# A change to a kernel

A Trainium2 kernel in raw Bass. Each change is traced through the code before it is run; then its result is given, and at the end why.

## The inputs

From the reference program:

~~~python
kernel_name = 'mk_vit_tower_d1_tok_img768_r4_a4e7ed'
~~~

The reference program's inputs, by name, type and shape:

~~~text
x: float32 [16, 3, 64, 64]
L0_tok_W0: float32 [64, 48]
L0_tok_b0: float32 [64]
L0_tok_W1: float32 [64, 192]
L0_tok_b1: float32 [64]
L0_tok_W2: float32 [64, 768]
L0_tok_b2: float32 [64]
L0_tok_Wf: float32 [192, 192]
L0_tok_bf: float32 [192]
L0_tok_idx0: int32 [4096]
L0_tok_idx1: int32 [1024]
L0_tok_idx2: int32 [256]
L0_attn_w_qkv: float32 [192, 576]
L0_attn_w_out: float32 [192, 192]
L0_attn_b_out: float32 [192]
L0_attn_ln_g: float32 [192]
L0_attn_ln_b: float32 [192]
L0_ffn_Wr: float32 [16, 192]
L0_ffn_W1: float32 [16, 192, 768]
L0_ffn_b1: float32 [16, 768]
L0_ffn_W2: float32 [16, 768, 192]
L0_ffn_b2: float32 [16, 192]
~~~

## The kernel

This version passes the check below. Parts that the changes do not touch are left out, as marked.

~~~python
import concourse.bass as bass
from concourse import mybir
from contextlib import ExitStack
def vit_tower(nc, x0, x1, x2, w0t, w1t, w2t, b012, wft, bf, idx0, idx1, idx2, w_qkv, w_out, b_out, ln_g, ln_b,
              wrt, ew1, eb1, ew2, eb2, c_ident, c_tri, c_interp1, c_interp2, c_iota, out):
    fp32, bf16, i32 = mybir.dt.float32, mybir.dt.bfloat16, mybir.dt.int32
    ALU, ACT, AX = mybir.AluOpType, mybir.ActivationFunctionType, mybir.AxisListType
    ds = bass.ds
    P = 128
    B, T, E = out.shape
    TT = T // P
    NT = B * TT
    GP = 16
    C0, C1, C2 = (a.shape[1] // B for a in (x0, x1, x2))
    T1, T2 = idx1.shape[0] // GP, idx2.shape[0] // GP
    EM = w0t.shape[1]
    KH = E // 2
    HD, HEADS = 16, E // 16
# ... lines 19 to 24 stand in the diff
    KM = KS + NPART
    X0, X1, X2 = GP * C0, GP * C1, GP * C2
    QC = 2 * E // P
    STAGE = (slice(0, 2), slice(2, QC))
    RUNS = {0: ((0, 0, P), (1, 0, E - P), (1, E - P, P)), 1: ((2, 0, P),)}
    NX1, NX2 = X1 // KH, X2 // P
    G1, B2 = GP // NX1, P // T2
    assert X0 + T2 + T1 == P
    NE, _, FF = ew1.shape
    FC = FF // P
# ... lines 35 to 45 left out
    KR, HC = E - P, FC // 2
    w1c_d = nc.dram_tensor("up_rest", (NE, P, FF // 2), fp32).ap()
# ... lines 48 to 51 left out
    with ctx:
        def sb(name, shape, dt=fp32):
            return ctx.enter_context(nc.sbuf_tensor(name, shape, dt))
# ... lines 55 to 82 left out
        lng_b = sb("lng_b", [P, E])
        lnb_b = sb("lnb_b", [P, E])
# ... lines 85 to 87 left out
        n_shared, n_pixels = 17800, 5840
        shared = sb("shared", [P, n_shared])
        pixels = sb("pixels", [P, n_pixels])
        def carve(memory, size):
# ... lines 92 to 113 left out
        g1 = carve(pixels, n_pixels)([T1, GP, B * C1])
        hrow = carve(pixels, n_pixels)([P, B, E])
        xs0 = sb("xs0", [P, TT, GP, C0])
        hr = sb("hr", [P, NT, E])
        st1 = sb("st1", [P, TT, 6])
        mv1 = sb("mv1", [P, TT, 2])
# ... lines 120 to 126 stand in the diff
        qs = [early([KM, HEADS, T], bf16) for p in range(2)]
        ks = [early([KM, HEADS, T], bf16) for p in range(2)]
        v = [sb(f"v{p}", [P, TT, HEADS, 2 * HD]) for p in range(2)]
        negmax = sb("negmax", [P, TT, HEADS])
        nmr = sb("nmr", [P, 2, TT, HH])
        nm = sb("nm", [P, 2, TT, NPART, HH], bf16)
        nmT = sb("nmT", [NPART * HH, 2, T], bf16)
        pT = early([P, HEADS, 2 * T])
# ... lines 135 to 140 stand in the diff
        x1Ts = under_qs([KH, B, NX1, T1])
        w2f = sb("w2f", [P, NX2, E])
        oT = sb("oT", [P, G, T])
        rden = sb("rden", [P, TT, HEADS])
        on = sb("on", [P, TT, HEADS, HD])
        onT = sb("onT", [KH, 2 * T])
        yb = sb("yb", [P, TT, E])
        st2 = sb("st2", [P, TT, 6])
        mv2 = sb("mv2", [P, TT, 2])
        rs2 = sb("rs2", [P, TT])
        var2 = sb("var2", [P, TT])
        yn = sb("yn", [P, TT, E])
        yg = sb("yg", [P, TT, E])
        yl = sb("yl", [P, TT, E])
        st3 = sb("st3", [P, TT, 6])
        mv3 = sb("mv3", [P, TT, 2])
        rs3 = sb("rs3", [P, TT])
        var3 = sb("var3", [P, TT])
        xrow = sb("xrow", [P, NT, E])
        x2T = sb("x2T", [KH, 2 * T])
        lg = sb("lg", [P, NT, NE])
        x2c = sb("x2c", [P, TT, E])
# ... lines 163 to 222 left out
        BK = ps("BK", [P, 8, 512])
        S, ST, M0, M1 = BK[:, 0:HU, :], BK[:, HU:2 * HU, :], BK[:, 6, :], BK[:, 7, :]
        H = [[BK[:, 2 * p + c // HC, c % HC * P:(c % HC + 1) * P] for c in range(FC)] for p in range(2)]
        XT = [BK[:, 4 + p, :] for p in range(2)]
        Y = [BK[:, 6 + p, 0:E] for p in range(2)]
        names = ("ld_const ld_idx0 ld_idx1 ld_idx2 ga0 ga1 ga2 dve_init pool_init ld_pad pool_xs "
                 "pe_xT pe_h pe_x1T pe_q pe_k pe_v pe_s pe_nmT pe_st pe_pv "
# ... lines 230 to 236 stand in the diff
                 "out_done st_w1c ld_b1 pe_b1 dve_b1 r_hot").split()
        s = {n: sem(n) for n in names}
# ... lines 239 to 262 stand in the diff
            if not (isinstance(count, int) and count <= 0):
# ... lines 264 to 270 stand in the diff
                return e, new
            def first(t, e, new):
                w = t % NW
                wait_prev(sp, s["m_s1"], t - NW + 1)
                sp.dma_start(w1a[w][:, :], ew1[ds(e, 1), 0:P, :].rearrange("a k f -> (a k) f"), cond=new) \
# ... lines 276 to 379 left out
        def moe_vector(dve):
            done = [0]
# ... lines 382 to 529 left out
        def _(sp):
# ... lines 531 to 533 left out
            consts = [
# ... lines 535 to 545 left out
                (bout_b[:, :], b_out.partition_broadcast(P)), (lng_b[:, :], ln_g.partition_broadcast(P)),
                (lnb_b[:, :], ln_b.partition_broadcast(P)),
            ]
            for dst, src in consts:
                sp.dma_start(dst, src).then_inc(s["ld_const"], 16)
# ... lines 551 to 565 stand in the diff
                        sp.dma_start(ks[p][at * HD:(at + 1) * HD, :, :],
                                     src[part].rearrange("(d h) t -> d h t", d=HD)).then_inc(s[f"ld_qk{p}"], 16)
                    return
                at = 0
                for nq in range(NPART, 0, -1):
# ... lines 571 to 585 stand in the diff
            sp.dma_start(g1_d.rearrange("(p c) n -> p c n", p=P), g1r[:, :, :]).then_inc(s["st_g1"], 16)
            sp.wait_ge(s["st_g2"], 16)
            sp.wait_ge(s["st_g1"], 16)
            sp.dma_start(g1[:, :, :], g1_d.rearrange("(t g) n -> t g n", g=GP)).then_inc(s["ld_g1"], 16)
            rows = g2_d.rearrange("(t g) (b c) -> b t g c", g=GP, c=C2)
            for b in range(B):
                at = b % B2 * T2
                sp.dma_start(x2r[at:at + T2, b // B2, :].rearrange("t (g c) -> t g c", c=C2), rows[b]) \
                    .then_inc(s["ld_x2"], 16)
            sp.wait_ge(s["act_o2"], 1)
            sp.dma_start(o2_d.rearrange("(k q) e -> q k e", q=P), o2s[:, :, :]).then_inc(s["st_o2"], 16)
# ... lines 597 to 606 stand in the diff
            sp.dma_start(rows[:, :, E:2 * P], xrow[:, :, P:E]).then_inc(s["st_x2"], 16)
            moe_loads(sp)
        @block.tensor
        def _(pe):
# ... lines 611 to 614 left out
            def fold():
# ... lines 616 to 620 left out
                transpose(flat[0:EM, X2 + X1:X2 + X1 + X0], w0s[:, :], X0).then_inc(s["pe_wT"], 1)
                pe.wait_ge(s["act_wT"], 1)
# ... lines 623 to 648 left out
            def level1():
# ... lines 650 to 658 left out
                for b in range(B):
# ... lines 660 to 662 left out
                    if b % 2:
                        last.then_inc(s["pe_o1"], 1)
                pe.wait_ge(s["act_o1"], B // 2)
                pe.wait_ge(s["dve_wf"], 2)
                pe.wait_ge(s["ld_o2"], 16)
            def f_xT(n):
                for c in range(TT):
                    last = transpose(M0[0:X0, c * P:(c + 1) * P], xs0[:, c, :, :].rearrange("p g c -> p (g c)"), P)
                last.then_inc(s["pe_xT"], 1)
            def f_h(n):
                pe.wait_ge(s["act_xT"], n + 1)
                for c in range(TT):
                    last = nc.tensor.matmul(M0[:, c * E:(c + 1) * E], hl[:, c * P:(c + 1) * P],
                                            hrow[:, ds(n, 1), :].rearrange("p a e -> p (a e)"), start=True, stop=True)
                last.then_inc(s["pe_h"], 1)
            def f_x1T(n):
                pe.wait_ge(s["dve_x1"], n + 1)
                for c in range(2):
                    for t in range(TT):
# ... lines 682 to 699 stand in the diff
                if u == 0:
                    pe.wait_ge(s[f"ld_qk{p}"], N_QK * half(i, p) + N_QK)
                wait_prev(pe, s["dve_max"], U * i + u)
                for t in range(TT):
                    for a in range(HU):
# ... lines 705 to 708 left out
            def a_nmT(i, v):
                pe.wait_ge(s["pool_nm"], 2 * i + v + 1)
                for t in range(TT):
                    last = nc.tensor.matmul(M1[0:NPART * HH, t * P:(t + 1) * P],
                                            nm[:, v, t, :, :].rearrange("p a h -> p (a h)"), ident16[:, :],
# ... lines 714 to 722 stand in the diff
                        last = nc.tensor.matmul(ST[:, a, t * T:(t + 1) * T], ks[p][:, h, t * P:(t + 1) * P],
                                                qs[p][:, h, :], start=True, stop=True)
                last.then_inc(s["pe_st"], 1)
# ... lines 726 to 732 stand in the diff
                                                pT[:, GU * g + a, t * T:(t + 1) * T],
                                                start=(t == 0), stop=(t == TT - 1))
                last.then_inc(s["pe_pv"], 1)
            def b_oT(j, t):
                if t == 0:
                    pe.wait_ge(s["act_oT"], G * j + G)
                else:
                    pe.wait_ge(s["dve_on"], TT * j + t)
                for g in range(G):
                    last = transpose(M1[:, g * P:(g + 1) * P], oT[:, g, t * P:(t + 1) * P], P)
                last.then_inc(s["pe_oT"], 1)
            def b_onT(j):
                pe.wait_ge(s["dve_on"], TT * j + TT)
# ... lines 746 to 751 left out
            def b_y(j):
                pe.wait_ge(s["act_onT"], j + 1)
# ... lines 754 to 759 left out
            def b_x2T(j):
                pe.wait_ge(s["dve_x2"], j + 1)
                for c in range(2):
                    for t in range(TT):
                        last = transpose(M1[0:KH, (c * TT + t) * P:(c * TT + t + 1) * P],
                                         x2c[:, t, c * KH:(c + 1) * KH], P)
                last.then_inc(s["pe_x2T"], 1)
            def b_lg(j):
# ... lines 768 to 854 stand in the diff
            act.wait_ge(s["ld_const"], n_const)
            def copies():
                act.wait_ge(s["pe_wT"], 1)
                nc.scalar.activation(wT[:, :], BK[0:EM, 0:2, :].rearrange("p b n -> p (b n)")[:, 0:X2 + X1 + X0],
                                     ACT.Copy).then_inc(s["act_wT"], 1)
                act.wait_ge(s["pe_wf"], 1)
                nc.scalar.activation(w2f[:, :, :].rearrange("p (b c) e -> p b c e", c=2),
                                     BK[:, 2:5, 0:2 * E].rearrange("p b (c e) -> p b c e", e=E), ACT.Copy)
                nc.scalar.activation(w1f[:, :, :], BK[0:KH, 5, 0:2 * E].rearrange("p (c e) -> p c e", e=E), ACT.Copy) \
                    .then_inc(s["act_wf"], 1)
                act.wait_ge(s["pe_x2T_"], 1)
                nc.scalar.activation(x2Ts[:, :, :, :].rearrange("p k c t -> p (k c t)"),
                                     BK[:, 0:3, :].rearrange("p b n -> p (b n)"), ACT.Copy).then_inc(s["act_x2T_"], 1)
                act.wait_ge(s["pe_o2"], 1)
                nc.scalar.activation(o2s[:, :, :], BK[:, 7, 0:2 * E].rearrange("p (k e) -> p k e", e=E), ACT.Copy) \
                    .then_inc(s["act_o2"], 1)
                act.wait_ge(s["pe_x1T_"], 1)
                nc.scalar.activation(x1Ts[:, :, :, :].rearrange("p b c t -> p (b c t)"),
                                     BK[0:KH, 0:4, :].rearrange("p b n -> p (b n)"), ACT.Copy).then_inc(s["act_x1T_"], 1)
                for b in range(B // 2):
                    act.wait_ge(s["pe_o1"], b + 1)
                    nc.scalar.activation(hrow[P - T1:P, 2 * b:2 * b + 2, :],
                                         BK[P - T1:P, b, 0:2 * E].rearrange("p (k e) -> p k e", e=E), ACT.Copy) \
                        .then_inc(s["act_o1"], 1)
            def f_xT(n):
# ... lines 880 to 894 stand in the diff
            def f_qk2(n, which, ready, done):
                act.wait_ge(ready, n + 1)
                c = STAGE[which]
                nc.scalar.activation(qk[:, 1, c, :], qkr[:, c, :], ACT.Copy).then_inc(done, 1)
            def f_v(n, p):
                act.wait_ge(s["pe_v"], n + 1)
                wait_prev(act, s["pe_pv"], G * (n - 1))
# ... lines 902 to 914 stand in the diff
                act.wait_ge(s["pe_pv"], G * i + u + 1)
                if u == 0:
                    wait_prev(act, s["pe_oT"], TT * i)
                nc.scalar.activation(oT[:, u, :], M1[:, 0:T], ACT.Copy).then_inc(s["act_oT"], 1)
            def b_onT(j):
                act.wait_ge(s["pe_onT"], j + 1)
                wait_prev(act, s["pe_yat"], j)
                nc.scalar.activation(onT[:, :], M1[0:KH, :], ACT.Copy).then_inc(s["act_onT"], 1)
            def b_x2T(j):
# ... lines 924 to 964 stand in the diff
            nc.vector.memset(ones[:, :], 1.0).then_inc(s["dve_init"], 1)
            for p in range(2):
                nc.vector.memset(v[p][:, :, :, :], 1.0)
                nc.vector.memset(ks[p][KS:KM, :, :], 1.0)
# ... lines 969 to 973 left out
            last.then_inc(s["dve_b"], 1)
# ... lines 975 to 977 left out
            dve.wait_ge(s["pe_wf"], 1)
            nc.vector.tensor_tensor(hbias[:, :], BK[:, 6, E:2 * E], bf_b[:, :], ALU.add)
            nc.vector.tensor_copy(w0f[:, :], BK[0:X0, 6, 0:E]).then_inc(s["dve_wf"], 1)
            dve.wait_ge(s["ld_g1"], 16)
            nc.vector.tensor_copy(g1t[:, :, :].rearrange("t b (g c) -> t b g c", c=C1),
                                  g1[:, :, :].rearrange("t g (b c) -> t b g c", c=C1)).then_inc(s["dve_g1"], 1)
# ... lines 984 to 1001 left out
            def f_h(n):
                dve.wait_ge(s["pe_h"], n + 1)
                dst = hr[:, ds(TT * n, TT), :]
                nc.vector.tensor_tensor(dst, M0[:, 0:TT * E].rearrange("p (t e) -> p t e", e=E),
                                        hbias[:, :].unsqueeze(1).to_broadcast([P, TT, E]), ALU.add) \
                    .then_inc(s["dve_h"], 1)
            def f_hst(n):
                apart(dve)
                dve.wait_ge(s["dve_h"], n + 1)
                wait_prev(dve, s["pool_rs1"], n)
                norm_stats(lambda t: hr[:, ds(TT * n + t, 1), :].rearrange("p a e -> p (a e)"),
                           st1, mv1, s["dve_st1"], s["dve_mv1"], n)
            def f_x1(n):
                dve.wait_ge(s["pool_rs1"], n + 1)
                wait_prev(dve, s["pe_x1T"], n)
                normalize(lambda t: xn1[:, t, :], lambda t: hr[:, ds(TT * n + t, 1), :].rearrange("p a e -> p (a e)"),
                          mv1, rs1).then_inc(s["dve_x1"], 1)
            def f_qk(n, which, ready, done):
                dve.wait_ge(ready, n + 1)
                c = STAGE[which]
                part = qk[:, 0, c, :]
                nc.vector.scalar_tensor_tensor(qkr[:, c, :], M0[:, 0:part.shape[1] * T].rearrange("p (c t) -> p c t", t=T),
                                               1.0, part, ALU.mult, ALU.subtract).then_inc(done, 1)
            def a_max(i, u):
                dve.wait_ge(s["pe_s"], U * i + u + 1)
                if u == 0:
                    wait_prev(dve, s["pool_nm"], 2 * i)
                nc.vector.tensor_reduce(negmax[:, :, HU * u:HU * u + HU].rearrange("p t h -> p h t"),
                                        S[:, :, :].rearrange("p a (t k) -> p a t k", t=TT), AX.X, ALU.max,
                                        negate=True).then_inc(s["dve_max"], 1)
            def b_on(j, t):
# ... lines 1033 to 1041 left out
            def b_yb(j):
                dve.wait_ge(s["pe_yat"], j + 1)
                nc.vector.tensor_tensor(yb[:, :, :], M1[:, 0:TT * E].rearrange("p (t e) -> p t e", e=E),
                                        bout_b[:, :].unsqueeze(1).to_broadcast([P, TT, E]), ALU.add) \
                    .then_inc(s["dve_yb"], 1)
            def b_yst(j):
                apart(dve)
                dve.wait_ge(s["dve_yb"], j + 1)
                norm_stats(lambda t: yb[:, t, :], st2, mv2, s["dve_st2"], s["dve_mv2"], j)
            def b_yn(j):
                dve.wait_ge(s["pool_rs2"], j + 1)
                wait_prev(dve, s["pool_h2"], j)
                normalize(lambda t: yn[:, t, :], lambda t: yb[:, t, :], mv2, rs2).then_inc(s["dve_yn"], 1)
            def b_stats(j):
                apart(dve)
                dve.wait_ge(s["pool_h2"], j + 1)
                wait_prev(dve, s["pool_rs3"], j)
                norm_stats(lambda t: hr[:, ds(TT * j + t, 1), :].rearrange("p a e -> p (a e)"),
                           st3, mv3, s["dve_st3"], s["dve_mv3"], j)
            def b_x2(j):
                dve.wait_ge(s["pool_rs3"], j + 1)
                wait_prev(dve, s["pool_r"], j)
                wait_prev(dve, s["pe_x2T"], j)
                normalize(lambda t: x2c[:, t, :], lambda t: hr[:, ds(TT * j + t, 1), :].rearrange("p a e -> p (a e)"),
# ... lines 1066 to 1109 stand in the diff
            nc.gpsimd.memset(mhalf[:, :], -0.5)
            nc.gpsimd.memset(epsc[:, :], EPS)
            nc.gpsimd.memset(padrow[:, :], 0.0).then_inc(s["pool_init"], 1)
# ... lines 1113 to 1134 left out
            def f_xs(n):
                wait_prev(pool, s["pe_xT"], n)
                nc.gpsimd.tensor_copy(xs0[:, :, :, :].rearrange("p t g c -> p (t g) c"),
                                      g0[:, :, :, ds(n * C0, C0)].rearrange("p t g c -> p (t g) c")) \
                    .then_inc(s["pool_xs"], 1)
            def rsqrt(rs, mv, var, ready, free, added, done, n):
                pool.wait_ge(ready, n + 1)
                wait_prev(pool, free, n)
                nc.gpsimd.tensor_tensor(var[:, :], mv[:, :, 1], epsc[:, :], ALU.add).then_inc(added, 1)
                pool.wait_ge(added, n + 1)
                nc.gpsimd.tensor_tensor(rs[:, :], var[:, :], mhalf[:, :], ALU.pow).then_inc(done, 1)
            def f_qk3(n, which, ready, done):
                pool.wait_ge(ready, n + 1)
                c = STAGE[which]
                nc.gpsimd.tensor_tensor(qk[:, 2, c, :], qkr[:, c, :], qk[:, 1, c, :], ALU.subtract).then_inc(done, 1)
            def a_nm(i, v):
                pool.wait_ge(s["dve_max"], U * i + 2 * v + 2)
# ... lines 1152 to 1154 left out
                nc.gpsimd.tensor_tensor(nm[:, v, :, 0, :], m, one, ALU.mult).then_inc(s["pool_nmp"], 1)
                pool.wait_ge(s["pool_nmp"], at + 1)
                nc.gpsimd.tensor_tensor(rest, m, nm[:, v, :, 0, :], ALU.subtract).then_inc(s["pool_nmp"], 1)
                pool.wait_ge(s["pool_nmp"], at + 2)
                nc.gpsimd.tensor_tensor(nm[:, v, :, 1, :], rest, one, ALU.mult).then_inc(s["pool_nmp"], 1)
# ... lines 1160 to 1201 stand in the diff
    pos = (np.arange(n_out, dtype=np.float32) + np.float32(0.5)) * np.float32(n_in / n_out) - np.float32(0.5)
    pos = np.clip(pos, 0.0, n_in - 1).astype(np.float32)
# ... lines 1204 to 1210 left out
def kernel(**inputs):
# ... lines 1212 to 1217 left out
    B, C, H, _ = x.shape
    T, P = 256, 128
# ... lines 1220 to 1242 left out
    args = [nc.dram_tensor(n, v.shape, mybir.dt.from_np(v.dtype), kind="ExternalInput").ap()
            for n, v in arrays.items()]
    args.append(nc.dram_tensor("out", (B, T, 192), mybir.dt.float32, kind="ExternalOutput").ap())
# ... lines 1246 to 1248 left out
~~~

## The check

Each version is built for the chip and then run in the instruction-level simulator with its race detector on. The run must end, and the outputs must be finite and agree with the reference within bounds. A version can fail by a data race, a semaphore race, a deadlock, NaN or inf, wrong values, a read of memory that it has not written, or a refusal by the build. The simulator fills memory that was never written with NaN and refuses most reads of bytes that still belong to an earlier tile.

## Change 1, to the kernel above

~~~diff
--- before.py
+++ after.py
@@ -19,6 +19,7 @@
     U, HU = 4, HEADS // 4
     HH = HEADS // 2
     G, GU = HEADS // 4, 4
+    TURN = (1, 0, 2, 3)
     NPART = 3
     QPART, KPART = (0, 1, 2, 0, 1, 0), (0, 0, 0, 1, 1, 2)
     KS = len(QPART) * HD
@@ -120,7 +121,6 @@
         rs1 = sb("rs1", [P, TT])
         var1 = sb("var1", [P, TT])
         xn1 = sb("xn1", [P, TT, E])
-        x1T = sb("x1T", [KH, 2, T])
         early = carve(shared, n_shared)
         qk = early([P, NPART, QC, T], bf16)
         qkr = early([P, QC, T])
@@ -135,6 +135,10 @@
         x2r = early([P, B // B2, X2])
         x2Ts = early([P, B // B2, NX2, P])
         o2s = early([P, B // B2, E])
+        x1T_ = [sb("x1T", [KH, 2, T])]
+        over_x2 = carve(shared, n_shared)
+        over_x2([P, NPART * QC * T // 2 + QC * T + 2 * HEADS * T + HEADS * 2 * T])
+        x1T_.append(over_x2([KH, 2, T]))
         under_qs = carve(shared, n_shared)
         under_qs([P, 5 * 2 * T])
         g1t = under_qs([T1, B, X1])
@@ -230,7 +234,7 @@
                  "pe_oT pe_onT pe_yat pe_x2T pe_lg act_xT act_x1T act_q act_k act_nmT act_exp "
                  "act_oT act_onT act_x2T dve_max pool_nmp pool_nm dve_on dve_rden dve_h dve_st1 dve_mv1 dve_x1 dve_q dve_k pool_q3 pool_k3 act_q2 act_k2 act_v "
                  "dve_yb dve_st2 dve_mv2 dve_yn dve_st3 dve_mv3 dve_x2 dve_lg pool_rs1 pool_rs2 pool_rs3 "
-                 "pe_wT act_wT pe_wf act_wf dve_wf dve_g1 dve_b pe_x2T_ act_x2T_ pe_o2 act_o2 st_o2 ld_x2 ld_o2 pe_x1T_ act_x1T_ pe_o1 act_o1 st_g2 st_g1 ld_g1 st_qk0 st_qk1 ld_qk0 ld_qk1 ld_mx0 ld_mx1 pool_var1 pool_var2 pool_var3 pool_ln pool_h2 pool_r "
+                 "pe_wT act_wT pe_wf act_wf dve_wf dve_g1 dve_b pe_x2T_ act_x2T_ pe_o2 act_o2 st_o2 ld_x2 ld_o2 pe_x1T_ act_x1T_ pe_o1 act_o1 st_g2 st_g1 ld_g1 st_qA0 st_qA1 st_qB0 st_qB1 ld_qk0 ld_qk1 ld_mx0 ld_mx1 pool_var1 pool_var2 pool_var3 pool_ln pool_h2 pool_r "
                  "r_dve r_ls r_exp r_cnt pe_rank pe_tot r_id r_tab r_meta oh_hi oh_lo oh_id oh_pe st_x2 "
                  "m_x0 m_x1 m_x2 m_x3 m_wa0 m_wa1 m_wa2 m_wb0 m_wb1 m_wb2 m_b0 m_b1 m_b2 m_tr m_xT m_s1 m_gelu m_s2 m_y "
                  "m_sc0 m_sc1 m_sc2 m_sc3 ld_p0 ld_p1 ld_p2 ld_p3 ld_p4 ld_p5 ld_p6 ld_p7 c_first c_out "
@@ -239,24 +243,20 @@
         N_QK = 16 * (NPART + len(KPART))
         n_const = 16 * 19
         block = ctx.enter_context(nc.Block())
-        def over_images(eng, step):
-            step(-2, 0, True, False, False, False, False)
-            step(-1, 1, True, True, False, False, False)
-            step(0, 0, True, True, True, False, False)
-            step(1, 1, True, True, True, True, False)
-            step(2, 0, True, True, True, True, True)
+        def over_images(eng, step, low, high, first):
+            def present(i):
+                return lambda d: 0 <= i + d < B
+            def everywhere(d):
+                return True
+            for i in range(-high, first):
+                step(i, i % 2, present(i))
             with eng.Fori(1, B // 2 - 2) as k:
-                step(2 * k + 1, 1, True, True, True, True, True)
-                step(2 * k + 2, 0, True, True, True, True, True)
-            step(B - 3, (B - 3) % 2, True, True, True, True, True)
-            step(B - 2, (B - 2) % 2, False, True, True, True, True)
-            step(B - 1, (B - 1) % 2, False, False, True, True, True)
-            step(B, B % 2, False, False, False, True, True)
-            step(B + 1, (B + 1) % 2, False, False, False, False, True)
+                step(2 * k + first - 2, first % 2, everywhere)
+                step(2 * k + first - 1, 1 - first % 2, everywhere)
+            for i in range(first + B - 6, B - low):
+                step(i, i % 2, present(i))
         def apart(eng):
             eng.wait_ge(s["ld_const"], n_const)
-        def more(n):
-            return not isinstance(n, int) or n + 1 < B
         def half(i, p):
             return (i - p) // 2
         def wait_prev(eng, which, count):
@@ -264,7 +264,7 @@
                 eng.wait_ge(which, count)
         def moe_loads(sp):
             sp.wait_ge(s["r_tab"], 1)
-            sp.wait_ge(s["st_w1c"], 32)
+            sp.wait_ge(s["st_w1c"], 32 * NE)
             def chosen(t):
                 e = sp.value_load(tab[0:1, t:t + 1], min_val=0, max_val=NE - 1)
                 new = None if t < NW else sp.value_load(r_new[0:1, t:t + 1], min_val=0, max_val=1)
@@ -551,15 +551,22 @@
             sp.dma_start(b1r[:, :], eb1).then_inc(s["ld_b1"], 16)
             sp.wait_ge(s["pool_init"], 4)
             sp.dma_start(x2_d[NT * P:NT * P + P, :], padrow[:, :]).then_inc(s["ld_pad"], 16)
+            def a_mx(m, p, v):
+                sp.wait_ge(s["act_nmT"], 2 * m + v + 1)
+                sp.dma_start(qs[p][KS:KM, v * HH:(v + 1) * HH, :], nmT[:, v, :]).then_inc(s[f"ld_mx{v}"], 16)
             def st_qk(n, p, which):
                 apart(sp)
                 sp.wait_ge(s["pool_k3" if which else "pool_q3"], n + 1)
                 for c, lo, hi in RUNS[which]:
                     at, w = (c * P + lo) % E, (c * P + lo) // E
                     sp.dma_start(qk_d[p, w][:, at:at + hi - lo, :].rearrange("b r t -> r b t"), qk[lo:hi, :, c, :]) \
-                        .then_inc(s[f"st_qk{p}"], 16)
-            def ld_qk(p, m, which):
-                sp.wait_ge(s[f"st_qk{p}"], 64 * m + 16 * which + 48)
+                        .then_inc(s[f"st_q{'B' if which else 'A'}{p}"], 16)
+            def ld_qk(n, p, which):
+                m = half(n, p)
+                wait_prev(sp, s["pe_st"], U * (n - 1))
+                sp.wait_ge(s[f"st_qA{p}"], 48 * m + 48)
+                if which:
+                    sp.wait_ge(s[f"st_qB{p}"], 16 * m + 16)
                 src = qk_d[p, which]
                 if which:
                     for at, part in enumerate(KPART):
@@ -571,15 +578,22 @@
                     sp.dma_start(qs[p][at * HD:(at + nq) * HD, :, :],
                                  src[0:nq].rearrange("b (d h) t -> b d h t", d=HD)).then_inc(s[f"ld_qk{p}"], 16)
                     at += nq
-            def step(i, p, ta, tb, att, clo, fin):
-                n, q = i + 1, 1 - p
-                if tb:
-                    m = half(n, q)
-                    st_qk(n, q, 0)
-                    ld_qk(q, m, 0)
-                    st_qk(n, q, 1)
-                if tb:
-                    ld_qk(q, m, 1)
+            def st_up(e):
+                for h in range(2):
+                    sp.dma_start(w1c_d[ds(e, 1), h * KR:(h + 1) * KR, :].rearrange("a k f -> (a k) f"),
+                                 ew1[ds(e, 1), P:E, h * (FF // 2):(h + 1) * (FF // 2)].rearrange("a k f -> (a k) f")) \
+                        .then_inc(s["st_w1c"], 16)
+            def step(i, p, on):
+                if on(2):
+                    st_qk(i + 2, p, 1)
+                    ld_qk(i + 2, p, 0)
+                    ld_qk(i + 2, p, 1)
+                if on(1):
+                    a_mx(i + 1, 1 - p, 0)
+                    st_up(i + 1)
+                    a_mx(i + 1, 1 - p, 1)
+                if on(3):
+                    st_qk(i + 3, 1 - p, 0)
             sp.wait_ge(s["ga2"], 16 * (T2 * GP // P))
             sp.dma_start(g2_d.rearrange("(p c) n -> p c n", p=P), g2[:, :, :]).then_inc(s["st_g2"], 16)
             sp.wait_ge(s["ga1"], 16 * (T1 * GP // P))
@@ -597,10 +611,8 @@
             sp.wait_ge(s["st_o2"], 16)
             sp.wait_ge(s["dve_g1"], 1)
             sp.dma_start(hrow[X0:X0 + T2, :, :], o2_d.rearrange("(b t) e -> t b e", t=T2)).then_inc(s["ld_o2"], 16)
-            for h in range(2):
-                sp.dma_start(w1c_d[:, h * KR:(h + 1) * KR, :], ew1[:, P:E, h * (FF // 2):(h + 1) * (FF // 2)]) \
-                    .then_inc(s["st_w1c"], 16)
-            over_images(sp, step)
+            assert NE == B
+            over_images(sp, step, 1, 3, 3)
             sp.wait_ge(s["pool_r"], B)
             rows = x2_d[0:NTOK, :].rearrange("(p t) e -> p t e", t=NT)
             sp.dma_start(rows[:, :, 0:E], xrow[:, :, :]).then_inc(s["st_x2"], 16)
@@ -682,18 +694,18 @@
                         last = transpose(M0[0:KH, (c * TT + t) * P:(c * TT + t + 1) * P],
                                          xn1[:, t, c * KH:(c + 1) * KH], P)
                 last.then_inc(s["pe_x1T"], 1)
-            def f_qk(n, which, free, done):
+            def f_qk(n, p, which, free, done):
                 pe.wait_ge(free, n + 1)
                 for c in range(QC)[STAGE[which]]:
                     for k in range(2):
                         last = nc.tensor.matmul(M0[:, c % 2 * T:(c % 2 + 1) * T], wqkv[:, k, c * P:(c + 1) * P],
-                                                x1T[:, k, :], start=(k == 0), stop=(k == 1))
+                                                x1T_[p][:, k, :], start=(k == 0), stop=(k == 1))
                 last.then_inc(done, 1)
-            def f_v(n):
-                pe.wait_ge(s["dve_k"], n + 1)
+            def f_v(n, p):
+                pe.wait_ge(s["act_x1T"], n + 1)
                 for t in range(TT):
                     for c in range(2):
-                        last = nc.tensor.matmul(M0[:, t * E:(t + 1) * E], x1T[:, c, t * P:(t + 1) * P],
+                        last = nc.tensor.matmul(M0[:, t * E:(t + 1) * E], x1T_[p][:, c, t * P:(t + 1) * P],
                                                 wqkv[:, c, 2 * E:3 * E], start=(c == 0), stop=(c == 1))
                 last.then_inc(s["pe_v"], 1)
             def a_s(i, p, u):
@@ -714,9 +726,9 @@
                                             start=True, stop=True)
                 last.then_inc(s["pe_nmT"], 1)
             def a_st(i, p, u):
-                if u % 2 == 0:
+                if u in (1, 2):
                     pe.wait_ge(s[f"ld_mx{u // 2}"], 16 * (i + 1))
-                wait_prev(pe, s["act_exp"], U * i + u)
+                wait_prev(pe, s["act_exp"], U * i + TURN.index(u))
                 for t in range(TT):
                     for a in range(HU):
                         h = HU * u + a
@@ -726,7 +738,7 @@
             def a_pv(i, p, g):
                 if g == 0:
                     pe.wait_ge(s["act_v"], i + 1)
-                pe.wait_ge(s["act_exp"], U * i + -(-GU * (g + 1) // HU))
+                pe.wait_ge(s["act_exp"], U * i + g + 2)
                 for t in range(TT):
                     for a in range(GU):
                         last = nc.tensor.matmul(M1[32 * a:32 * a + 32, 0:T], v[p][:, t, GU * g + a, :],
@@ -768,87 +780,105 @@
                 pe.wait_ge(s["act_x2T"], j + 1)
                 for t in range(TT):
                     for c in range(2):
-                        last = nc.tensor.matmul(M0[:, t * NE:(t + 1) * NE],
+                        last = nc.tensor.matmul(M0[:, TT * E + t * NE:TT * E + (t + 1) * NE],
                                                 x2T[:, (c * TT + t) * P:(c * TT + t + 1) * P], wr[:, c, :],
                                                 start=(c == 0), stop=(c == 1))
                 last.then_inc(s["pe_lg"], 1)
-            def step(i, p, ta, tb, att, clo, fin):
-                n2, n, j, j2 = i + 2, i + 1, i - 1, i - 2
-                if att:
-                    a_s(i, p, 0)
-                if clo:
-                    pe.wait_ge(s["act_oT"], G * j + 2)
-                    a_pv(j, 1 - p, 2)
-                if tb:
-                    wait_prev(pe, s["dve_lg"], j2)
-                    f_x1T(n)
-                if clo:
-                    b_oT(j, 0)
-                if att:
-                    a_s(i, p, 1)
-                if clo:
-                    b_oT(j, 1)
-                if tb:
-                    f_qk(n, 0, s["act_x1T"], s["pe_q"])
-                if att:
-                    a_s(i, p, 2)
-                    if clo:
-                        pe.wait_ge(s["dve_on"], TT * j + TT)
-                    a_nmT(i, 0)
-                if tb:
-                    f_qk(n, 1, s["dve_q"], s["pe_k"])
-                if att:
-                    a_s(i, p, 3)
-                if clo:
-                    if att:
-                        pe.wait_ge(s["act_nmT"], 2 * i + 1)
-                    b_onT(j)
-                if att:
-                    a_st(i, p, 0)
-                if clo:
-                    b_y(j)
-                if ta:
-                    pe.wait_ge(s["pool_xs"], n2 + 1)
-                if tb:
-                    f_v(n)
-                if att:
-                    pe.wait_ge(s["dve_yb"], j + 1) if clo else pe.wait_ge(s["act_nmT"], 2 * i + 1)
-                    a_nmT(i, 1)
-                if ta:
-                    if tb:
-                        apart(pe)
-                        pe.wait_ge(s["act_v"], n + 1)
-                    f_xT(n2)
-                if att:
-                    a_st(i, p, 1)
-                if fin:
-                    if att:
+            def step(i, p, on):
+                q = 1 - p
+                if on(-2):
+                    if on(-1):
+                        pe.wait_ge(s["dve_yb"], i)
+                    else:
+                        wait_prev(pe, s["act_x2T"], i - 2)
+                    b_x2T(i - 2)
+                if on(0):
+                    a_st(i, p, 2)
+                if on(3):
+                    pe.wait_ge(s["pool_xs"], i + 4)
+                    if on(1):
+                        pe.wait_ge(s["act_v"], i + 2)
+                    else:
+                        wait_prev(pe, s["dve_k"], i + 3)
+                if on(1):
+                    a_s(i + 1, q, 1)
+                if on(3):
+                    apart(pe)
+                    f_xT(i + 3)
+                if on(0):
+                    if on(-2):
+                        pe.wait_ge(s["act_x2T"], i - 1)
+                    elif on(-1):
+                        pe.wait_ge(s["dve_yb"], i)
+                    else:
                         pe.wait_ge(s["act_nmT"], 2 * i + 2)
-                    elif clo:
-                        pe.wait_ge(s["dve_yb"], j + 1)
-                    b_x2T(j2)
-                if ta:
-                    f_h(n2)
-                if att:
-                    a_st(i, p, 2)
-                    pe.wait_ge(s["act_x2T"], j2 + 1) if fin else pe.wait_ge(s["act_nmT"], 2 * i + 2)
                     a_pv(i, p, 0)
-                if fin:
-                    if ta:
-                        pe.wait_ge(s["dve_h"], n2 + 1)
-                    elif tb:
-                        pe.wait_ge(s["act_v"], n + 1)
-                    else:
-                        wait_prev(pe, s["dve_lg"], j2)
-                    b_lg(j2)
-                if att:
                     a_st(i, p, 3)
+                if on(3):
+                    f_h(i + 3)
+                if on(0):
                     pe.wait_ge(s["act_oT"], G * i + 1)
                     a_pv(i, p, 1)
+                if on(1):
+                    a_s(i + 1, q, 2)
+                if on(0):
+                    pe.wait_ge(s["act_oT"], G * i + 2)
+                    a_pv(i, p, 2)
+                if on(-2):
+                    if on(3):
+                        pe.wait_ge(s["dve_h"], i + 4)
+                    elif on(1):
+                        pe.wait_ge(s["act_v"], i + 2)
+                    else:
+                        wait_prev(pe, s["dve_lg"], i - 2)
+                    b_lg(i - 2)
+                if on(1):
+                    if on(0):
+                        pe.wait_ge(s["act_oT"], G * i + 3)
+                    a_nmT(i + 1, 0)
+                    a_s(i + 1, q, 3)
+                if on(0):
+                    if on(1):
+                        pe.wait_ge(s["act_nmT"], 2 * i + 3)
+                    b_oT(i, 0)
+                if on(3):
+                    if on(-2):
+                        pe.wait_ge(s["dve_lg"], i - 1)
+                    f_x1T(i + 3)
+                if on(0):
+                    b_oT(i, 1)
+                if on(3):
+                    f_qk(i + 3, q, 0, s["act_x1T"], s["pe_q"])
+                if on(0):
+                    b_onT(i)
+                if on(1):
+                    a_st(i + 1, q, 1)
+                if on(2):
+                    a_s(i + 2, p, 0)
+                if on(1):
+                    if on(0):
+                        pe.wait_ge(s["act_onT"], i + 1)
+                    else:
+                        pe.wait_ge(s["act_nmT"], 2 * i + 3)
+                    a_nmT(i + 1, 1)
+                if on(3):
+                    f_qk(i + 3, q, 1, s["dve_q"], s["pe_k"])
+                if on(0):
+                    if on(1):
+                        pe.wait_ge(s["act_nmT"], 2 * i + 4)
+                    b_y(i)
+                if on(1):
+                    a_st(i + 1, q, 0)
+                if on(2):
+                    if on(3):
+                        pe.wait_ge(s["dve_k"], i + 4)
+                    else:
+                        pe.wait_ge(s["act_v"], i + 2)
+                    f_v(i + 2, p)
             fold()
             level2()
             level1()
-            over_images(pe, step)
+            over_images(pe, step, -2, 3, 3)
             moe_tensor(pe)
         @block.scalar
         def _(act):
@@ -880,15 +910,14 @@
                 act.wait_ge(s["pe_xT"], n + 1)
                 wait_prev(act, s["pe_h"], n)
                 nc.scalar.activation(hl[0:X0, :], M0[0:X0, 0:T], ACT.Copy).then_inc(s["act_xT"], 1)
-            def f_x1T(n):
+            def f_x1T(n, p):
                 act.wait_ge(s["pe_x1T"], n + 1)
-                wait_prev(act, s["pe_v"], n)
-                nc.scalar.activation(x1T[:, :, :].rearrange("p c t -> p (c t)"), M0[0:KH, :], ACT.Copy) \
+                wait_prev(act, s["pe_v"], n - 1)
+                nc.scalar.activation(x1T_[p][:, :, :].rearrange("p c t -> p (c t)"), M0[0:KH, :], ACT.Copy) \
                     .then_inc(s["act_x1T"], 1)
             def f_qk(n, p, which, ready, done):
                 act.wait_ge(ready, n + 1)
-                if which == 0:
-                    wait_prev(act, s[f"st_qk{1 - p}"], 64 * half(n + 1, 1 - p))
+                wait_prev(act, s[f"st_q{'B' if which else 'A'}{1 - p}"], (16 if which else 48) * half(n + 1, 1 - p))
                 part = qk[:, 0, STAGE[which], :]
                 nc.scalar.activation(part, M0[:, 0:part.shape[1] * T].rearrange("p (c t) -> p c t", t=T), ACT.Copy) \
                     .then_inc(done, 1)
@@ -902,13 +931,12 @@
                 nc.scalar.activation(v[p][:, :, :, 0:HD],
                                      M0[:, 0:TT * E].rearrange("p (t h d) -> p t h d", t=TT, d=HD), ACT.Copy) \
                     .then_inc(s["act_v"], 1)
-            def a_nmT(i, p, v):
+            def a_nmT(i, v):
                 act.wait_ge(s["pe_nmT"], 2 * i + v + 1)
+                wait_prev(act, s[f"ld_mx{v}"], 16 * i)
                 nc.scalar.activation(nmT[:, v, :], M1[0:NPART * HH, 0:T], ACT.Copy).then_inc(s["act_nmT"], 1)
-                act.wait_ge(s["act_nmT"], 2 * i + v + 1)
-                act.dma_start(qs[p][KS:KM, v * HH:(v + 1) * HH, :], nmT[:, v, :]).then_inc(s[f"ld_mx{v}"], 16)
             def a_exp(i, u):
-                act.wait_ge(s["pe_st"], U * i + u + 1)
+                act.wait_ge(s["pe_st"], U * i + TURN.index(u) + 1)
                 wait_prev(act, s["pe_pv"], G * (i - 1) + (HU * u + HU - 1) // GU + 1)
                 nc.scalar.activation(pT[:, HU * u:HU * u + HU, :], ST[:, :, :], ACT.Exp).then_inc(s["act_exp"], 1)
             def a_oT(i, u):
@@ -924,41 +952,41 @@
                 act.wait_ge(s["pe_x2T"], j + 1)
                 wait_prev(act, s["pe_lg"], j)
                 nc.scalar.activation(x2T[:, :], M1[0:KH, :], ACT.Copy).then_inc(s["act_x2T"], 1)
-            def step(i, p, ta, tb, att, clo, fin):
-                n2, n, j, j2 = i + 2, i + 1, i - 1, i - 2
-                if clo:
-                    a_oT(j, 2)
-                if tb:
-                    f_x1T(n)
-                    f_qk(n, 1 - p, 0, s["pe_q"], s["act_q"])
-                if att:
-                    a_nmT(i, p, 0)
-                if tb:
-                    f_qk2(n, 0, s["dve_q"], s["act_q2"])
-                    f_qk(n, 1 - p, 1, s["pe_k"], s["act_k"])
-                if clo:
-                    b_onT(j)
-                if tb:
-                    f_qk2(n, 1, s["dve_k"], s["act_k2"])
-                if att:
-                    a_exp(i, 0)
-                if tb:
-                    f_v(n, 1 - p)
-                if att:
-                    a_nmT(i, p, 1)
-                if ta:
-                    f_xT(n2)
-                if att:
-                    a_exp(i, 1)
-                if fin:
-                    b_x2T(j2)
-                if att:
+            def step(i, p, on):
+                q = 1 - p
+                if on(2):
+                    f_qk2(i + 2, 1, s["dve_k"], s["act_k2"])
+                if on(1):
+                    f_v(i + 1, q)
+                if on(-2):
+                    b_x2T(i - 2)
+                if on(0):
                     a_exp(i, 2)
+                if on(3):
+                    f_xT(i + 3)
+                if on(0):
                     a_oT(i, 0)
                     a_exp(i, 3)
                     a_oT(i, 1)
+                    a_oT(i, 2)
+                if on(1):
+                    a_nmT(i + 1, 0)
+                if on(3):
+                    f_x1T(i + 3, q)
+                    f_qk(i + 3, q, 0, s["pe_q"], s["act_q"])
+                if on(0):
+                    b_onT(i)
+                if on(3):
+                    f_qk2(i + 3, 0, s["dve_q"], s["act_q2"])
+                if on(1):
+                    a_nmT(i + 1, 1)
+                    a_exp(i + 1, 1)
+                if on(3):
+                    f_qk(i + 3, q, 1, s["pe_k"], s["act_k"])
+                if on(1):
+                    a_exp(i + 1, 0)
             copies()
-            over_images(act, step)
+            over_images(act, step, -2, 3, 3)
             moe_scalar(act)
         @block.vector
         def _(dve):
@@ -1066,44 +1094,43 @@
                           mv3, rs3).then_inc(s["dve_x2"], 1)
             def b_lg(j):
                 dve.wait_ge(s["pe_lg"], j + 1)
-                nc.vector.tensor_copy(lg[:, ds(TT * j, TT), :], M0[:, 0:TT * NE].rearrange("p (t e) -> p t e", e=NE)) \
+                nc.vector.tensor_copy(lg[:, ds(TT * j, TT), :], M0[:, TT * E:TT * E + TT * NE].rearrange("p (t e) -> p t e", e=NE)) \
                     .then_inc(s["dve_lg"], 1)
-            def step(i, p, ta, tb, att, clo, fin):
-                n2, n, j, j2 = i + 2, i + 1, i - 1, i - 2
-                if att:
-                    a_max(i, 0)
-                if clo:
-                    b_on(j, 0)
-                if att:
-                    a_max(i, 1)
-                if clo:
-                    b_on(j, 1)
-                if tb:
-                    f_qk(n, 0, s["act_q"], s["dve_q"])
-                if att:
-                    a_max(i, 2)
-                if tb:
-                    f_qk(n, 1, s["act_k"], s["dve_k"])
-                if att:
-                    a_max(i, 3)
-                if clo:
-                    b_yb(j)
-                if clo:
-                    b_yst(j)
-                if fin:
-                    b_x2(j2)
-                if clo:
-                    b_yn(j)
-                if ta:
-                    f_h(n2)
-                    f_hst(n2)
-                if clo:
-                    b_stats(j)
-                if fin:
-                    b_lg(j2)
-                if ta:
-                    f_x1(n2)
-            over_images(dve, step)
+            def step(i, p, on):
+                if on(-1):
+                    b_yst(i - 1)
+                if on(1):
+                    a_max(i + 1, 1)
+                if on(-1):
+                    b_yn(i - 1)
+                if on(3):
+                    f_h(i + 3)
+                    f_hst(i + 3)
+                if on(1):
+                    a_max(i + 1, 2)
+                if on(3):
+                    f_x1(i + 3)
+                if on(-2):
+                    b_lg(i - 2)
+                if on(0):
+                    b_on(i, 0)
+                if on(1):
+                    a_max(i + 1, 3)
+                if on(0):
+                    b_on(i, 1)
+                if on(3):
+                    f_qk(i + 3, 0, s["act_q"], s["dve_q"])
+                if on(-1):
+                    b_stats(i - 1)
+                if on(3):
+                    f_qk(i + 3, 1, s["act_k"], s["dve_k"])
+                if on(-1):
+                    b_x2(i - 1)
+                if on(0):
+                    b_yb(i)
+                if on(2):
+                    a_max(i + 2, 0)
+            over_images(dve, step, -2, 3, 3)
             moe_vector(dve)
         @block.gpsimd
         def _(pool):
@@ -1160,42 +1187,45 @@
                 pool.wait_ge(s["pool_nmp"], at + 3)
                 nc.gpsimd.tensor_tensor(nm[:, v, :, 2, :], rest, nm[:, v, :, 1, :], ALU.subtract) \
                     .then_inc(s["pool_nm"], 1)
-            def step(i, p, ta, tb, att, clo, fin):
-                n2, n, j, j2 = i + 2, i + 1, i - 1, i - 2
-                if att:
-                    a_nm(i, 0)
-                if tb:
-                    f_qk3(n, 0, s["act_q2"], s["pool_q3"])
-                if att:
-                    a_nm(i, 1)
-                if tb:
-                    f_qk3(n, 1, s["act_k2"], s["pool_k3"])
-                if clo:
-                    hj = hr[:, ds(TT * j, TT), :]
-                    rsqrt(rs2, mv2, var2, s["dve_mv2"], s["dve_yn"], s["pool_var2"], s["pool_rs2"], j)
-                    pool.wait_ge(s["dve_yn"], j + 1)
-                    nc.gpsimd.tensor_tensor(yg[:, :, :], yn[:, :, :], lng_b[:, :].unsqueeze(1).to_broadcast([P, TT, E]),
-                                            ALU.mult).then_inc(s["pool_ln"], 1)
-                    pool.wait_ge(s["pool_ln"], 2 * j + 1)
-                    nc.gpsimd.tensor_tensor(yl[:, :, :], yg[:, :, :], lnb_b[:, :].unsqueeze(1).to_broadcast([P, TT, E]),
-                                            ALU.add).then_inc(s["pool_ln"], 1)
-                    pool.wait_ge(s["pool_ln"], 2 * j + 2)
-                    nc.gpsimd.tensor_tensor(hj, hj, yl[:, :, :], ALU.add).then_inc(s["pool_h2"], 1)
-                    apart(pool)
-                    pool.wait_ge(s["pool_h2"], j + 1)
-                if fin:
-                    hj2 = hr[:, ds(TT * j2, TT), :]
-                    pool.wait_ge(s["dve_x2"], j2 + 1)
-                    nc.gpsimd.tensor_copy(xrow[:, ds(TT * j2, TT), :], x2c[:, :, :])
-                    nc.gpsimd.tensor_tensor(hj2, hj2, x2c[:, :, :], ALU.add).then_inc(s["pool_r"], 1)
-                if ta:
-                    rsqrt(rs1, mv1, var1, s["dve_mv1"], s["dve_x1"], s["pool_var1"], s["pool_rs1"], n2)
-                if clo:
-                    rsqrt(rs3, mv3, var3, s["dve_mv3"], s["dve_x2"], s["pool_var3"], s["pool_rs3"], j)
-                if ta and more(n2):
-                    f_xs(n2 + 1)
-            f_xs(0)
-            over_images(pool, step)
+            def ln(j):
+                hj = hr[:, ds(TT * j, TT), :]
+                pool.wait_ge(s["dve_yn"], j + 1)
+                nc.gpsimd.tensor_tensor(yg[:, :, :], yn[:, :, :], lng_b[:, :].unsqueeze(1).to_broadcast([P, TT, E]),
+                                        ALU.mult).then_inc(s["pool_ln"], 1)
+                pool.wait_ge(s["pool_ln"], 2 * j + 1)
+                nc.gpsimd.tensor_tensor(yl[:, :, :], yg[:, :, :], lnb_b[:, :].unsqueeze(1).to_broadcast([P, TT, E]),
+                                        ALU.add).then_inc(s["pool_ln"], 1)
+                pool.wait_ge(s["pool_ln"], 2 * j + 2)
+                nc.gpsimd.tensor_tensor(hj, hj, yl[:, :, :], ALU.add).then_inc(s["pool_h2"], 1)
+                apart(pool)
+                pool.wait_ge(s["pool_h2"], j + 1)
+            def res(j):
+                hj = hr[:, ds(TT * j, TT), :]
+                pool.wait_ge(s["dve_x2"], j + 1)
+                nc.gpsimd.tensor_copy(xrow[:, ds(TT * j, TT), :], x2c[:, :, :])
+                nc.gpsimd.tensor_tensor(hj, hj, x2c[:, :, :], ALU.add).then_inc(s["pool_r"], 1)
+            def step(i, p, on):
+                if on(2):
+                    f_qk3(i + 2, 1, s["act_k2"], s["pool_k3"])
+                if on(-2):
+                    res(i - 2)
+                if on(4):
+                    f_xs(i + 4)
+                if on(-1):
+                    rsqrt(rs2, mv2, var2, s["dve_mv2"], s["dve_yn"], s["pool_var2"], s["pool_rs2"], i - 1)
+                if on(1):
+                    a_nm(i + 1, 0)
+                if on(3):
+                    rsqrt(rs1, mv1, var1, s["dve_mv1"], s["dve_x1"], s["pool_var1"], s["pool_rs1"], i + 3)
+                if on(-1):
+                    ln(i - 1)
+                if on(1):
+                    a_nm(i + 1, 1)
+                if on(-1):
+                    rsqrt(rs3, mv3, var3, s["dve_mv3"], s["dve_x2"], s["pool_var3"], s["pool_rs3"], i - 1)
+                if on(3):
+                    f_qk3(i + 3, 0, s["act_q2"], s["pool_q3"])
+            over_images(pool, step, -2, 4, 2)
             moe_gpsimd(pool)
 def _interpolation(n_in, n_out):
     import numpy as np
~~~

### Trace

1. Diff by hunk:
 - `TURN = (1, 0, 2, 3)` is the new head-group order.
 - `x1T` becomes the pair `x1T_`, the second half carved from `shared`.
 - `st_qk0/1` split into `st_qA0/1` and `st_qB0/1`.
 - `over_images` takes `low, high, first`; `more` goes.
 - `st_w1c` target becomes `32 * NE`.
 - SP gains `a_mx` (from ScalarE) and `st_up`; `ld_qk` gains a `pe_st` wait.
 - PE, ACT, DVE and Pool steps are reordered. Logits move to `M0[:, TT * E + ...]`. `a_st`, `a_exp`, `a_pv` and `f_v` get changed waits.

2. Shapes. T=256, TT=2, E=192, HEADS=12, HU=3, G=3, KS=96, KM=99, QC=3. The copy into `w2f` gives NX2=6, `w1f` gives NX1=2. `x2Ts` spans 1536 columns with T2=16 and B2=8, so B=16. The build needs NE=16 by `assert NE == B`; NE comes from `ew1.shape`, and the line that binds `ew1` to an input is not printed.

3. Loop ranges.
 - PE/ACT/DVE: -3..2 static, k=1..5 gives 3..12, then `range(13, 18)`. Parity `first % 2`=1 fits i=3. In the loop i+3 reaches 15 and i-2 starts at 1.
 - Pool: -4..1, 2..11, 12..17; i+4 reaches 15 at i=11.
 - SP: -3..2, 3..12, 13..14; `st_up(i + 1)` covers 0..15.
 - `present(i)` binds i per call. No image is skipped or repeated.

4. Does the second `x1T_` overlay something live? The skip is 1152+768+6144+6144=14208 columns, which is where `x2r` follows `pT`; 512 columns stay inside `x2r`'s 1536. `x2r` is read in level 2 on PE. ACT's first write there, `f_x1T(1, 1)`, waits `pe_x1T`, later in PE order. Total 14208+1536+1536+384=17664, below 17800.
 Rewriting: `wait_prev(act, s["pe_v"], n - 1)` covers `f_v(n-2)`, the previous user of that half.

5. `M1` (bank 7). PE order in step i: b_x2T(i-2), a_pv 0,1,2, a_nmT(i+1,0), b_oT 0,1, b_onT, a_nmT(i+1,1), b_y. Every write must follow the last read.
 - b_x2T: `dve_yb` ≥ i. At i=17, `act_x2T` ≥ 15.
 - a_pv 0: `act_x2T` ≥ i-1; i=1 `dve_yb` ≥ 1; i=0 `act_nmT` ≥ 2.
 - a_pv 1,2 and a_nmT 0: `act_oT` 3i+1, 3i+2, 3i+3.
 - b_oT 0: `act_nmT` ≥ 2i+3; at i=15 its own `act_oT` wait.
 - b_oT 1 and b_onT: `dve_on`. a_nmT 1: `act_onT`, or at i=-1 `act_nmT` ≥ 1. b_y: `act_nmT` ≥ 2i+4.
 Each reader has its wait.

6. `M0` (bank 6): f_xT, f_h, b_lg, f_x1T, f_qk twice, f_v.
 - f_xT(i+3): `act_v` ≥ i+2 covers f_v(i+1); at i=-2 `dve_k` ≥ 1.
 - f_h follows `act_xT`; b_lg follows `dve_h`; f_x1T follows `dve_lg` ≥ i-1 and `dve_x1`; f_v follows `dve_k` ≥ i+4.
 - Drain: at i=13, b_lg(11) writes columns 384..415, then f_v(15) has only `act_v` ≥ 15 and `act_x1T` ≥ 16 of its own. Can DVE still be reading that bank? Earlier in the step PE waited `dve_on` in b_oT(13,1) and b_onT. DVE's b_lg(11) stands before b_on(13,0), and the Trainium skill on PSUM calls VectorE's queue strict FIFO, while the VectorE page adds that the next op does not start until the pipe empties. So the read ends before `dve_on` moves.
 - i=14: `act_v` ≥ 16. i=15..17: `dve_lg` ≥ i-2.
 Columns end at 384+32=416.

7. Order 1,0,2,3. PE issues a_st(i+1,1) and a_st(i+1,0) in step i, 2 and 3 in step i+1. `TURN.index` gives exp counts 4i+0,1,2,3; ACT issues exp in that same order. Group g needs exp units {0,1}, {1,2}, {2,3}: counts 2,3,4, equal to g+2. For u=1 the wait is `ld_mx0`, for u=2 `ld_mx1`: the first user of each half. `pT` is protected by `pe_pv` 2,1,3,3 past G*(i-1), covering each unit's last old reader.

8. `nmT` and its DMA. SP waits `act_nmT` ≥ 2m+v+1 and writes rows 96..98 of `qs[p]`. ACT waits `ld_mx{v}` ≥ 16*i before rewriting `nmT`, so that DMA has landed. Old readers of these rows, a_st(m-2), precede a_nmT(m) in PE order. One transfer per `ld_mx{v}` is in flight.

9. qk stores. A has three runs (48), B one (16).
 - ACT's reuse wait uses half(n+1,1-p): n=1 gives 1, n=2 gives 1, n=3 gives 2: exactly image n-1's stores. Pool and DVE writes of the other parts and `qkr` follow through `act_q`/`act_k`.
 - `ld_qk(n)` waits 48m+48, 16m+16 and `pe_st` ≥ 4(n-1), which ends image n-2's reads of `qs`/`ks`.
 - Could st_qk(n+2) overwrite `qk_d` while loads of n run? Its data needs PE f_qk(n+2,0) in step n-1; PE waited all 96 counts of `ld_qk` at a_s(n,0) in step n-2. Closed.

10. Deadlock, middle step.
 - SP: st_qk(i+2,1) needs Pool's first instruction, fed by ACT's first and last step's `dve_k`. ld_qk needs a_st(i,3), early on PE. a_mx(i+1,0) precedes a_st(i+1,1); a_mx(i+1,1) needs a_nmT(i+1,1), after a_s(i+2,0), whose load SP issued earlier.
 - DVE a_max(i+1,1) feeds Pool a_nm(i+1,0) and PE a_s(i+1,2). f_h feeds rsqrt1, then f_x1. b_lg needs PE b_lg, which needs `dve_h`, already done.
 - b_yn(i-1) feeds Pool ln, which precedes a_nm(i+1,1); `pool_h2` feeds b_stats, and rsqrt3 feeds b_x2(i-1).
 - b_x2(i-1) also needs res(i-2) and b_x2T(i-2), both early. ACT f_qk(i+3,1) needs st_qB of i+2, SP's first store this step.
 No cycle.

11. Deadlock, ends. Step -2: f_xT(1) waits `dve_k` 1 from step -3; a_s(0,0) waits loads SP issues in -2. Step -1: f_xT(2) waits `act_v` 1, met by f_v(0) issued at the end of PE step -2. Pool f_xs(1) in -3 needs `pe_xT` 1. In the tail all producers sit at or before their consumers' step.

12. S and statistics. a_s(i+2,0) waits `dve_max` 4(i+2), the last reading of S. `mv2` is rewritten by b_yst(i-1) after b_yn(i-2) waited `pool_rs2`; `negmax` waits `pool_nm`. `yn` waits `pool_h2`, `x2c` waits `pool_r` and `pe_x2T`.

13. `st_up` sends two DMAs of 16 per expert; 16 experts give 512=32*NE. Only the full total is waited on, so concurrent increments confuse nothing. The Trainium skill on DMA says a full count means the data landed.

14. Weighing. The riskiest access is f_v(15) beside the logits read at i=13, closed by `pe.wait_ge(s["dve_on"], TT * j + t)`. Next is the `x2r` overlay, closed by `act.wait_ge(s["pe_x1T"], n + 1)`. No fault emerged; residual doubt lies in NE and in left-out lines. The forecast is a pass.

Verdict before the run: it passes the check (chance of passing: 82 in 100).

### Result

The version passed the check. It also gave the right result on a Trainium2 chip.

## Why change 1 passed

A near version failed with a data race:

~~~text
PsumBankConflict: PSUM bank conflict (core 0): PE WRITE(BK) and the earlier DVE READ(BK) both use PSUM bank 6, partitions 0-31, and nothing orders them: the earlier instruction is DVE instruction #104 and engine PE is only synchronized with DVE instructions through #101.
Prior Instruction I-9849 : DVE TensorTensor wait:S[pe_h]>=6 out=[dt.float32@hr_set+1920:[[6144, 128], [1, 384]]] in=[dt.float32@BK_set+3072:[[4096, 128], [1, 384]], dt.float32@hbias_set:[[192, 128], [0, 2], [1, 192]]] op=AluOpType.add  update:S[dve_h]++1
[cut]
~~~

From that version to this one:

~~~diff
--- before.py
+++ after.py
@@ -749,5 +749,4 @@
                 if t == 0:
                     pe.wait_ge(s["act_oT"], G * j + G)
-                    apart(pe)
                 else:
                     pe.wait_ge(s["dve_on"], TT * j + t)
@@ -796,12 +795,14 @@
                 if on(0):
                     a_st(i, p, 2)
-                if on(1):
-                    a_s(i + 1, q, 1)
-                if on(3):
+                if on(3):
+                    pe.wait_ge(s["pool_xs"], i + 4)
                     if on(1):
                         pe.wait_ge(s["act_v"], i + 2)
                     else:
                         wait_prev(pe, s["dve_k"], i + 3)
-                    pe.wait_ge(s["pool_xs"], i + 4)
+                if on(1):
+                    a_s(i + 1, q, 1)
+                if on(3):
+                    apart(pe)
                     f_xT(i + 3)
                 if on(0):
@@ -825,4 +826,10 @@
                     a_pv(i, p, 2)
                 if on(-2):
+                    if on(3):
+                        pe.wait_ge(s["dve_h"], i + 4)
+                    elif on(1):
+                        pe.wait_ge(s["act_v"], i + 2)
+                    else:
+                        wait_prev(pe, s["dve_lg"], i - 2)
                     b_lg(i - 2)
                 if on(1):
~~~

The tightest place is `b_lg(i - 2)`. Its matmuls write `M0[:, TT * E + ...]`, columns 384 onward of bank 6, soon after `f_h(i + 3)` put columns 0 to 383 there for VectorE to read. Separate columns do not help: the Trainium skill on PSUM says two engines on one bank and 32-partition quadrant collide whatever the columns, and the message reports just such a bank conflict.

The line that keeps it right is `pe.wait_ge(s["dve_h"], i + 4)`.

The near version lacks that block. Its message names the DVE read: `wait:S[pe_h]>=6`, output at `hr_set+1920`, and 1920 = 2 × 5 × 192, so it is `f_h(5)`, traced in step i=2. The PE write is `b_lg(0)`: step 2 issues it after `f_h(5)`, and the next write of `M0`, `f_x1T(5)`, waits for `dve_x1`. Of the waits printed between, `act_x2T` and `act_oT` say nothing of that read, and `dve_max` in `a_s(3, 1, 2)` reaches only `a_max(3, 1)`, which VectorE issues before `f_h(5)`. PE was ordered only through DVE #101, and the read is #104. With the added line PE waits for `dve_h` 6, which `f_h(5)` itself raises.

The kernel before the change had the same guard ahead of `b_lg(j2)`: `pe.wait_ge(s["dve_h"], n2 + 1)`. The chip also gave the right result for this version.

The trace in hindsight. Step 6 decided it: "b_lg follows dve_h" is the ordering the near version lacked, though it was stated without its count, and step 14 named `f_v(15)` as riskiest instead.

Step 6 is false in "the next op does not start until the pipe empties": the VectorE page adds that a next op that is not held starts earlier. The strict FIFO it also cites stands. That closure further rested on `b_on`, whose body is left out.

Step 9 is false in "all 96 counts of `ld_qk`": `N_QK = 16 * (NPART + len(KPART))` is 16 × 9 = 144, and 96 is the share of the six K loads alone. Its conclusion stands, since `a_s(n, 0)` waits for the full `N_QK`.

The recounted ranges, 17664 columns, `pe_pv` counts 2,1,3,3 and 512 = 32 × 16 agree. The result settles the doubt on NE, since `assert NE == B` held; the row length 6144 = 32 × 192 in the near run confirms B = 16.

To carry over. When a reordering puts a matmul into a PSUM bank that VectorE may still be reading, check for a wait that covers that read, for instance on the reader's own semaphore or on one that a later VectorE compute instruction raises, at the right count, even where the columns are disjoint.
